# Reworked tail of the second layer: last chunk's normalisations moved onto Vector and Scalar, with a new expert item order

A Trainium2 kernel in raw Bass, reviewed for correctness before it was run.

## The reference

~~~python
import numpy as np
import jax
import jax.numpy as jnp
def _softmax(x, axis=-1):
    return jax.nn.softmax(x, axis=axis)
def _gelu(x):
    return jax.nn.gelu(x, approximate=True)
def _silu(x):
    return jax.nn.silu(x)
def _sigmoid(x):
    return jax.nn.sigmoid(x)
def _layernorm(x, axis=-1, eps=1e-05):
    m = jnp.mean(x, axis=axis, keepdims=True)
    v = jnp.var(x, axis=axis, keepdims=True)
    return (x - m) / jnp.sqrt(v + eps)
def _scatter_add(tgt, idx, src, axis=0):
    return tgt.at[idx].add(src)
def _segment_sum(src, seg, n):
    return jax.ops.segment_sum(src, seg, n)
kernel_name = 'mk_seq_preln_d1_jaxref_r8_125f78'
def setup_inputs(seed: int=0):
    np.random.seed(seed)
    _w = jnp.asarray
    def _L0_attn_setup():
        import jax, jax.numpy as jnp
        import numpy as np
        B, S, DM = (2, 256, 128)
        H, D = (16, 64)
        def _rel_pos_enc(seq_len: int, dim: int) -> jnp.ndarray:
            positions = jnp.arange(seq_len, dtype=jnp.float32)[:, None]
            div_term = jnp.exp(jnp.arange(0, dim, 2, dtype=jnp.float32) * -(np.log(10000.0) / dim))
            pe = jnp.zeros((seq_len, dim), dtype=jnp.float32)
            pe = pe.at[:, 0::2].set(jnp.sin(positions * div_term))
            pe = pe.at[:, 1::2].set(jnp.cos(positions * div_term))
            return pe
        key = jax.random.key(seed)
        k1, k2, k3 = jax.random.split(key, 3)
        x = jax.random.normal(k1, (B, S, DM), dtype=jnp.float32)
        W_qkv = jax.random.normal(k2, (DM, 3 * H * D), dtype=jnp.float32) / np.sqrt(DM)
        b_qkv = jnp.zeros((3 * H * D,), dtype=jnp.float32)
        W_out = jax.random.normal(k3, (H * D, DM), dtype=jnp.float32) / np.sqrt(H * D)
        b_out = jnp.zeros((DM,), dtype=jnp.float32)
        return {'x': x, 'W_qkv': W_qkv, 'b_qkv': b_qkv, 'W_out': W_out, 'b_out': b_out}
    _L0_attn_in = _L0_attn_setup()
    def _L0_ffn_setup():
        import jax, jax.numpy as jnp
        import numpy as np
        D_MODEL = 128
        N_HEAD = 16
        HEAD_DIM = D_MODEL // N_HEAD
        D_FF = 512
        N_EXPERTS = 4
        EPS = 1e-05
        def _layer_norm(x, gamma, beta):
            mu = jnp.mean(x, axis=-1, keepdims=True)
            var = jnp.mean((x - mu) ** 2, axis=-1, keepdims=True)
            return (x - mu) / jnp.sqrt(var + EPS) * gamma + beta
        key = jax.random.key(seed)
        ks = jax.random.split(key, 20)
        f32 = jnp.float32
        sc = 1.0 / np.sqrt(D_MODEL)
        scf = 1.0 / np.sqrt(D_FF)
        return {'src': jax.random.normal(ks[0], (4, 64, D_MODEL), f32), 'Wq': jax.random.normal(ks[1], (D_MODEL, D_MODEL), f32) * sc, 'bq': jnp.zeros((D_MODEL,), f32), 'Wk': jax.random.normal(ks[2], (D_MODEL, D_MODEL), f32) * sc, 'bk': jnp.zeros((D_MODEL,), f32), 'Wv': jax.random.normal(ks[3], (D_MODEL, D_MODEL), f32) * sc, 'bv': jnp.zeros((D_MODEL,), f32), 'Wo': jax.random.normal(ks[4], (D_MODEL, D_MODEL), f32) * sc, 'bo': jnp.zeros((D_MODEL,), f32), 'router_w': jax.random.normal(ks[5], (D_MODEL, 1), f32) * 0.05, 'router_b': jnp.zeros((1,), f32), 'W1': jax.random.normal(ks[6], (N_EXPERTS, D_MODEL, D_FF), f32) * sc, 'b1': jnp.zeros((N_EXPERTS, D_FF), f32), 'W2': jax.random.normal(ks[7], (N_EXPERTS, D_FF, D_MODEL), f32) * scf, 'b2': jnp.zeros((N_EXPERTS, D_MODEL), f32), 'ln1_g': jnp.ones((D_MODEL,), f32), 'ln1_b': jnp.zeros((D_MODEL,), f32), 'ln2_g': jnp.ones((D_MODEL,), f32), 'ln2_b': jnp.zeros((D_MODEL,), f32)}
    _L0_ffn_in = _L0_ffn_setup()
    _d = {'L0_attn_x': _L0_attn_in['x'], 'L0_attn_W_qkv': _L0_attn_in['W_qkv'], 'L0_attn_b_qkv': _L0_attn_in['b_qkv'], 'L0_attn_W_out': _L0_attn_in['W_out'], 'L0_attn_b_out': _L0_attn_in['b_out'], 'L0_ffn_Wq': _L0_ffn_in['Wq'], 'L0_ffn_bq': _L0_ffn_in['bq'], 'L0_ffn_Wk': _L0_ffn_in['Wk'], 'L0_ffn_bk': _L0_ffn_in['bk'], 'L0_ffn_Wv': _L0_ffn_in['Wv'], 'L0_ffn_bv': _L0_ffn_in['bv'], 'L0_ffn_Wo': _L0_ffn_in['Wo'], 'L0_ffn_bo': _L0_ffn_in['bo'], 'L0_ffn_router_w': _L0_ffn_in['router_w'], 'L0_ffn_router_b': _L0_ffn_in['router_b'], 'L0_ffn_W1': _L0_ffn_in['W1'], 'L0_ffn_b1': _L0_ffn_in['b1'], 'L0_ffn_W2': _L0_ffn_in['W2'], 'L0_ffn_b2': _L0_ffn_in['b2'], 'L0_ffn_ln1_g': _L0_ffn_in['ln1_g'], 'L0_ffn_ln1_b': _L0_ffn_in['ln1_b'], 'L0_ffn_ln2_g': _L0_ffn_in['ln2_g'], 'L0_ffn_ln2_b': _L0_ffn_in['ln2_b']}
    _x0 = _d['L0_attn_x']
    _d['L0_attn_x'] = jax.random.normal(jax.random.fold_in(jax.random.key(seed), 1), (1, 2048, 128), dtype=_x0.dtype)
    del _x0
    return _d
def reference(L0_attn_x, L0_attn_W_qkv, L0_attn_b_qkv, L0_attn_W_out, L0_attn_b_out, L0_ffn_Wq, L0_ffn_bq, L0_ffn_Wk, L0_ffn_bk, L0_ffn_Wv, L0_ffn_bv, L0_ffn_Wo, L0_ffn_bo, L0_ffn_router_w, L0_ffn_router_b, L0_ffn_W1, L0_ffn_b1, L0_ffn_W2, L0_ffn_b2, L0_ffn_ln1_g, L0_ffn_ln1_b, L0_ffn_ln2_g, L0_ffn_ln2_b):
    def _L0_attn_ref(x, W_qkv, b_qkv, W_out, b_out):
        import jax, jax.numpy as jnp
        import numpy as np
        B, S, DM = (2, 256, 128)
        H, D = (16, 64)
        def _rel_pos_enc(seq_len: int, dim: int) -> jnp.ndarray:
            positions = jnp.arange(seq_len, dtype=jnp.float32)[:, None]
            div_term = jnp.exp(jnp.arange(0, dim, 2, dtype=jnp.float32) * -(np.log(10000.0) / dim))
            pe = jnp.zeros((seq_len, dim), dtype=jnp.float32)
            pe = pe.at[:, 0::2].set(jnp.sin(positions * div_term))
            pe = pe.at[:, 1::2].set(jnp.cos(positions * div_term))
            return pe
        b, s, _ = x.shape
        qkv = x @ W_qkv + b_qkv
        qkv = qkv.reshape(b, s, 3, H, D)
        q, k, v = (qkv[:, :, 0], qkv[:, :, 1], qkv[:, :, 2])
        pos_enc = _rel_pos_enc(s, D)
        k = k + pos_enc[None, :, None, :]
        scale = jnp.sqrt(jnp.asarray(D, dtype=x.dtype))
        scores = jnp.einsum('bqhd,bkhd->bhqk', q, k) / scale
        attn = jax.nn.softmax(scores, axis=-1)
        out = jnp.einsum('bhqk,bkhd->bqhd', attn, v)
        out = out.reshape(b, s, H * D)
        return out @ W_out + b_out
    def _L0_ffn_ref(src, Wq, bq, Wk, bk, Wv, bv, Wo, bo, router_w, router_b, W1, b1, W2, b2, ln1_g, ln1_b, ln2_g, ln2_b):
        import jax, jax.numpy as jnp
        import numpy as np
        D_MODEL = 128
        N_HEAD = 16
        HEAD_DIM = D_MODEL // N_HEAD
        D_FF = 512
        N_EXPERTS = 4
        EPS = 1e-05
        def _layer_norm(x, gamma, beta):
            mu = jnp.mean(x, axis=-1, keepdims=True)
            var = jnp.mean((x - mu) ** 2, axis=-1, keepdims=True)
            return (x - mu) / jnp.sqrt(var + EPS) * gamma + beta
        B, T, _ = src.shape
        q = (src @ Wq + bq).reshape(B, T, N_HEAD, HEAD_DIM)
        k = (src @ Wk + bk).reshape(B, T, N_HEAD, HEAD_DIM)
        v = (src @ Wv + bv).reshape(B, T, N_HEAD, HEAD_DIM)
        scale = HEAD_DIM ** (-0.5)
        scores = jnp.einsum('bqhd,bkhd->bhqk', q, k) * scale
        probs = jax.nn.softmax(scores, axis=-1)
        attn = jnp.einsum('bhqk,bkhd->bqhd', probs, v).reshape(B, T, D_MODEL)
        attn = attn @ Wo + bo
        x = _layer_norm(src + attn, ln1_g, ln1_b)
        keys = (x @ router_w + router_b)[..., 0]
        expert_idx = jnp.remainder(jnp.floor(keys).astype(jnp.int32), N_EXPERTS)
        ff_out = jnp.zeros_like(x)
        for e in range(N_EXPERTS):
            h = jax.nn.relu(x @ W1[e] + b1[e])
            y = h @ W2[e] + b2[e]
            ff_out = ff_out + jnp.where((expert_idx == e)[..., None], y, 0.0)
        return _layer_norm(x + ff_out, ln2_g, ln2_b)
    x = L0_attn_x
    x = x + _L0_attn_ref(_layernorm(x, axis=-1), L0_attn_W_qkv, L0_attn_b_qkv, L0_attn_W_out, L0_attn_b_out)
    x = x + _L0_ffn_ref(_layernorm(x, axis=-1), L0_ffn_Wq, L0_ffn_bq, L0_ffn_Wk, L0_ffn_bk, L0_ffn_Wv, L0_ffn_bv, L0_ffn_Wo, L0_ffn_bo, L0_ffn_router_w, L0_ffn_router_b, L0_ffn_W1, L0_ffn_b1, L0_ffn_W2, L0_ffn_b2, L0_ffn_ln1_g, L0_ffn_ln1_b, L0_ffn_ln2_g, L0_ffn_ln2_b)
    return x
_drawn_inputs = setup_inputs
def setup_inputs(seed=0):
    import zlib
    import numpy as np
    out = dict(_drawn_inputs(seed))
    spreads = {'L0_attn_b_qkv': (0.0, 0.1),
     'L0_attn_b_out': (0.0, 0.1),
     'L0_ffn_bq': (0.0, 0.411),
     'L0_ffn_bk': (0.0, 0.8),
     'L0_ffn_bv': (0.0, 0.1),
     'L0_ffn_bo': (0.0, 0.1),
     'L0_ffn_b1': (0.0, 0.269),
     'L0_ffn_b2': (0.0, 0.1),
     'L0_ffn_ln1_g': (1.0, 0.2),
     'L0_ffn_ln1_b': (0.0, 0.1),
     'L0_ffn_ln2_g': (1.0, 0.2),
     'L0_ffn_ln2_b': (0.0, 0.1)}
    factors = {}
    for name, (base, spread) in spreads.items():
        noise = np.random.default_rng([zlib.crc32(name.encode()), seed]).standard_normal(out[name].shape)
        drawn = base * np.exp(spread * noise) if base else spread * noise
        out[name] = jnp.asarray(drawn.astype(out[name].dtype))
    for name, factor in factors.items():
        out[name] = (out[name] * factor).astype(out[name].dtype)
    return out
~~~

## The kernel before

This version passed the check below.

Parts that the change does not touch are left out, as marked.

~~~python
from contextlib import ExitStack
import numpy as np
import concourse.bass as bass
from concourse import mybir
F32 = mybir.dt.float32
F32R = mybir.dt.float32r
I32 = mybir.dt.int32
ACT = mybir.ActivationFunctionType
ALU = mybir.AluOpType
AX = mybir.AxisListType
S = 2048
DM = 128
NT = S // 128
CW = 512
NC = S // CW
QT = CW // 128
EPS = 1e-5
H1, D1 = 16, 64
PAIRS = H1 // 2
CHUNKS1 = PAIRS * NC
LAST1 = CHUNKS1 - 1
STEPS1 = NT // 2
SCALE1 = D1 ** -0.5
SLOTS1 = 8
POOL_ADDS = 11
DVE_ADDS = 4
LAST_POOL_ADDS = 7
LAST_DVE_ADDS = 7
H2, D2 = 16, 8
GROUPS = H2 // 4
# ... lines 31 to 33 left out
VW = 16
MROW = 3 * D2
E, FF = 4, 512
FT = FF // 128
# ... lines 38 to 40 left out
RING = 3
COUPLES = [(q, kc) for kc in range(NC) for q in range(QT)]
# ... lines 43 to 111 left out
SPLIT_BY_DVE = [("K2", 0, 3)]
EARLY2 = STEPS2 - MAX2_STEPS
def tiles2(n, t):
    to = n + 1 if t < MAX2_STEPS else n + 2
    q, kc = divmod((t + EARLY2) % STEPS2, NC)
    if to >= BLOCKS2:
        return [], []
    return [(to, h, q, kc) for h in (2, 3)], [(to, h, q, kc) for h in (0, 1)]
def experts(c):
    items = [("h", c, 0, f) for f in range(FT)]
    for e in range(E):
        for q in range(QT):
            items.append(("yo", c, e, q))
            if e + 1 < E:
                items.append(("h", c, e + 1, q))
    return items
FF_STEPS = (2, 4, 5, 6, 7, 8, 9, 10, 11, 13, 14)
def items2(n, t):
    c, g = divmod(n, GROUPS)
    items = []
    if n < 2:
        if n == 0 and t in (3, 6):
            items.append(("V2", {3: 2, 6: 3}[t]))
        if t in (5, 7, 8, 9):
            items.append(("K2", n + 2, (5, 7, 8, 9).index(t)))
    if t == 1 and n > 0:
        items.append(("o", n - 1))
    if t == 4 and n + 2 < BLOCKS2:
        items.append(("Q2", n + 2))
    if t == MAX2_STEPS and n + 1 < BLOCKS2:
        items.append(("fin2", n + 1))
    if c > 0:
        if g == 0:
            items += {5: [("ot", c - 1)], 7: [("wo", c - 1)], 14: [("xt", c - 1)], 15: [("rk", c - 1)]}.get(t, [])
        elif t in FF_STEPS:
            k = FF_STEPS.index(t) + len(FF_STEPS) * (g - 1)
            items += experts(c - 1)[k:k + 1]
    return items
def start2():
    def tiles(kc):
        return [("max2", 0, h, q, kc) for q in range(QT) for h in (2, 3, 0, 1)]
    early = [("max2", 1, h, 0, kc) for kc in range(NC) for h in (2, 3, 0, 1)]
    return ([("sums", LAST1)] + tiles(2)[:6] + [("y", LAST1)] + tiles(2)[6:] + [("T2", 3), ("K2", 0, 3)] + early[:4]
            + tiles(3) + early[4:8] + [("fin2", 0), ("K2", 1, 3)] + early[8:])
def end2():
    c = NC - 1
    return [("o", BLOCKS2 - 1), ("ot", c), ("wo", c), ("xt", c), ("rk", c)] + experts(c)
def uses2():
    uses = start2()
    for n in range(BLOCKS2):
        for t in range(STEPS2):
            for couple in tiles2(n, t):
                uses += [("max2", *x) for x in couple]
            uses += items2(n, t)
    return uses + end2()
USES = uses1() + uses2()
USE = {key: n for n, key in enumerate(USES)}
assert len(USE) == len(USES)
assert all(("h", c, e, f) in USE and ("yo", c, e, f) in USE for c in range(NC) for e in range(E) for f in range(FT))
def build(nc, x, w_pairs, wout_pairs, bqk_pairs, bv_pairs, b_out, pos, wqk_groups, wv2, bqk_groups, bv2,
          parts, w_o, b_o, router_w, router_b, w1, b1, w2, b2, ln1_g, ln1_b, ln2_g, ln2_b, identity, out):
    ctx = ExitStack()
    with ctx:
        def sb(name, shape, dt=F32):
            return ctx.enter_context(nc.sbuf_tensor(name, shape, dt))
        def sem(name):
            return ctx.enter_context(nc.semaphore(name))
# ... lines 179 to 218 left out
        rs = sb("rs", [128, 16])
        halves = sb("halves", [128, QT])
        lnv = sb("lnv", [128, 3 * NC, 5, QT])
        stats = sb("stats", [128, NT, 6])
        credit = stats[:].rearrange("p t n -> p (t n)")
        mv = sb("mv", [128, NT, 2])
        std = sb("std", [128, NT])
        rstd = sb("rstd", [128, NT])
        prob_flat = prob[:].rearrange("p s h n -> p (s h n)")
        prob2 = prob_flat[:, 0:4096].rearrange("p (a r k n) -> p a r k n", a=2, r=2, k=2)
        hid = prob_flat[:, 4096:8192].rearrange("p (a f n) -> p a f n", a=2, f=FT)
        w2_sb = sb("w2_sb", [128, E, FT, 128])
        ff = sb("ff", [128, 2, QT, DM])
        own_row = sb("own_row", [128, QT, DM])
        xn_tok = prob_flat[:, 0:2048].rearrange("p (t n) -> p t n", t=NT)
        ot = sb("ot", [128, 2, CW])
        tail_rows = sb("tail_rows", [128, 5 + E, DM])
        b1_sb = sb("b1_sb", [128, E * FT])
        rb_sb = sb("rb_sb", [128, 1])
        wo_sb = sb("wo_sb", [128, DM])
        rw_sb = sb("rw_sb", [128, 1])
        keys = sb("keys", [128, 4, NT])
        keys_i = sb("keys_i", [128, NT], I32)
        mask = sb("mask", [128, E, NT])
        sc = [ctx.enter_context(nc.psum_tensor(f"scores{h}", [128, 2, CW], F32)) for h in range(2)]
        acc_o = ctx.enter_context(nc.psum_tensor("acc_o", [128, CW], F32))
        ring = [ctx.enter_context(nc.psum_tensor(f"ring{n}", [128, CW], F32)) for n in range(RING)]
# ... lines 246 to 256 left out
        qh_ready, kh_ready, kl_ready = sem("qh_ready"), sem("kh_ready"), sem("kl_ready")
        blank = sem("blank")
        ld2, w1_ld, ld3 = sem("ld2"), sem("w1_ld"), sem("ld3")
        stats2, rstd_ready, s_ready, x1b_ready, s_row = sem("stats2"), sem("rstd_ready"), sem("s_ready"), sem("x1b_ready"), sem("s_row")
        v2_ones, q2_ready, rounded_ready = sem("v2_ones"), sem("q2_ready"), sem("rounded_ready")
        k2_ready = [sem(f"k2_ready{g}") for g in range(GROUPS)]
        sc2_ready = [sem(f"sc2_ready{u}") for u in range(2)]
        exp2_done = [sem(f"exp2_done{u}") for u in range(2)]
        pv2_done, o2_copied, rs2_ready = sem("pv2_done"), sem("o2_copied"), sem("rs2_ready")
        mx2_ready, m2_dma = sem("mx2_ready"), sem("m2_dma")
        pool_own = sem("pool_own")
        stats3, stats4, rstd3, rstd4 = sem("stats3"), sem("stats4"), sem("rstd3"), sem("rstd4")
        x_ready, mask_ready, ff_ready = sem("x_ready"), sem("mask_ready"), sem("ff_ready")
        out_ready, out_dma = sem("out_ready"), [sem(f"out_dma{a}") for a in range(2)]
        def bank_of(key):
            return USE[key] % RING
        def nth(key):
            return USE[key] // RING + 1
        def wait_full(engine, key):
            engine.wait_ge(full[bank_of(key)], nth(key))
        def wait_free(engine, key):
            engine.wait_ge(free[bank_of(key)], nth(key))
        def pool_adds(T):
            return POOL_ADDS * (T // NT) + max(T % NT, 1)
        def dve_adds(T):
            return DVE_ADDS * (T // NT) + T % NT - POOL_ADDS
        block = ctx.enter_context(nc.Block())
        @block.tensor
        def _(pe):
# ... lines 286 to 370 left out
            def sums(k):
                pe.wait_ge(dve_acc, DVE_ADDS * (k + 1) if k < LAST1 else DVE_ADDS * k + LAST_DVE_ADDS)
                bank = begin(("sums", k))
                if k == LAST1:
# ... lines 375 to 380 left out
            def y(k):
                bank = begin(("y", k))
                for q in range(QT):
                    pe.wait_ge(onorm_ready, k + 1 if k < LAST1 else k + 1 + q)
                    last = nc.tensor.matmul(bank[:, q * 128:(q + 1) * 128], onorm[:, q * 128:(q + 1) * 128],
                                            wout_sb[:, k // NC, :], start=True, stop=True)
# ... lines 387 to 455 left out
            def values2(T):
# ... lines 457 to 464 left out
                for u in range(2):
                    pe.wait_ge(exp2_done[u], T + 1)
                    for i in range(2):
                        h = 2 * u + i
                        last = nc.tensor.matmul(acc_o[32 * h:32 * h + VW, :], v2[:, t, 4 * (n % GROUPS) + h, :],
                                                prob2[:, u, T % 2, i, :], start=(t == 0), stop=(t == NT - 1))
                last.then_inc(pv2_done, 1)
            def o_rows(n):
                pe.wait_ge(o2_copied, n + 1)
# ... lines 474 to 483 left out
            def o_proj(c):
                wait_free(pe, ("ot", c))
                bank = begin(("wo", c))
                for q in range(QT):
# ... lines 488 to 490 left out
            def x_turn(c):
                pe.wait_ge(x_ready, c + 1)
                bank = begin(("xt", c))
                for q in range(QT):
                    last = nc.tensor.transpose(bank[:, q * 128:(q + 1) * 128], s_sb[:, c * QT + q, :], ident[:])
                end(last, ("xt", c))
            def router(c):
                wait_free(pe, ("xt", c))
                bank = begin(("rk", c))
                for q in range(QT):
# ... lines 501 to 503 left out
            def hidden(c, e, f):
                wait_free(pe, ("xt", c))
                pe.wait_ge(w1_ld, 16)
                bank = begin(("h", c, e, f))
# ... lines 508 to 564 left out
            for k in range(CHUNKS1):
                for j in range(STEPS1):
                    for n in range(2):
                        T = NT * k + 2 * (j + 1) + n
# ... lines 569 to 587 left out
            for n in range(BLOCKS2):
                for t in range(STEPS2):
                    T = STEPS2 * n + t
# ... lines 591 to 601 left out
        def _(act):
            def deviation(n):
                act.wait_ge(var_ready, n)
                nc.scalar.activation(std[:], std[:], ACT.Sqrt).then_inc(std_ready, 1)
            def v_copy(p, b):
                wait_full(act, ("V", p, b))
                nc.scalar.activation(v1[:, p % 2, b * QT:(b + 1) * QT, :], ring[bank_of(("V", p, b))][:]
                                     .rearrange("p (t n) -> p t n", t=QT), ACT.Copy).then_inc(free[bank_of(("V", p, b))], 1)
            def sums_copy(k):
                wait_full(act, ("sums", k))
                if k > 0:
                    act.wait_ge(rec_ready, QT * k)
                nc.scalar.activation(ssum[:], ring[bank_of(("sums", k))][:], ACT.Copy).then_inc(free[bank_of(("sums", k))], 1)
            def exps(T):
                act.wait_ge(sc_ready[T % 2], 2 * (T // 2) + 2)
                if T >= SLOTS1:
                    old = T - SLOTS1
                    act.wait_ge(pv_done, old // 2 + 1)
                    if old % NT <= POOL_ADDS:
                        act.wait_ge(pool_acc, pool_adds(old))
                    else:
                        act.wait_ge(dve_acc, dve_adds(old))
                nc.scalar.activation(prob[:, T % SLOTS1, :, :], sc[T % 2][:, :, :], ACT.Exp, scale=SCALE1).then_inc(exp_done, 1)
            def copy_o1(k):
                act.wait_ge(pv_done, STEPS1 * (k + 1))
                if k > 0:
                    act.wait_ge(onorm_ready, k)
                nc.scalar.activation(oraw[:, 0, :], acc_o[:], ACT.Copy).then_inc(o_copied, 1)
            def exps2(T, u):
                act.wait_ge(sc2_ready[u], 2 * (T + 1))
                if T >= 2:
                    act.wait_ge(pv2_done, T - 1)
                nc.scalar.activation(prob2[:, u, T % 2, :, :], sc[u][:, :, :], ACT.Exp, scale=SCALE2).then_inc(exp2_done[u], 1)
            def copy_o2(n):
                act.wait_ge(pv2_done, STEPS2 * (n + 1))
                if n >= 2:
                    wait_full(act, ("o", n - 2))
                nc.scalar.activation(oraw[:, n % 2, :], acc_o[:], ACT.Copy).then_inc(o2_copied, 1)
            def copy_side(key, to, bank):
                wait_full(act, key)
                nc.scalar.activation(to, bank, ACT.Copy).then_inc(free[bank_of(key)], 1)
            def item2(it):
                kind = it[0]
                bank = ring[bank_of(it)]
                if kind == "V2":
                    b = it[1]
                    copy_side(it, v2[:, b * QT:(b + 1) * QT, :, 0:D2], bank[:].rearrange("p (t h n) -> p t h n", t=QT, h=H2))
                elif it == ("T2", NC - 1):
                    copy_side(it, xnt[:, it[1] * CW:(it[1] + 1) * CW], bank[:])
                elif kind == "ot":
                    copy_side(it, ot[:, it[1] % 2, :], bank[:])
                elif kind == "xt":
                    copy_side(it, xnt[:, it[1] * CW:(it[1] + 1) * CW], bank[:])
                elif kind == "h":
                    c, e, f = it[1:]
                    wait_full(act, it)
                    if E * c + e >= 2:
                        wait_full(act, ("yo", *divmod(E * c + e - 2, E), QT - 1))
                    nc.scalar.activation(hid[:, e % 2, f, :], bank[:], ACT.Relu,
                                         bias=b1_sb[:, e * FT + f:e * FT + f + 1]).then_inc(free[bank_of(it)], 1)
# ... lines 662 to 667 left out
            for k in range(CHUNKS1):
                for j in range(STEPS1):
                    for n in range(2):
                        T = NT * k + 2 * (j + 1) + n
# ... lines 672 to 680 left out
                copy_o1(k)
            act.wait_ge(ld3, 16 * LOADS3)
            for it in start2():
                item2(it)
            exps2(0, 0)
            exps2(0, 1)
            for n in range(BLOCKS2):
                for t in range(STEPS2):
                    T = STEPS2 * n + t + 1
                    if T < STEPS2 * BLOCKS2:
                        exps2(T, 0)
                        exps2(T, 1)
                    for it in items2(n, t):
                        item2(it)
                copy_o2(n)
            for it in end2():
                item2(it)
        @block.gpsimd
        def _(pool):
            def split_keys(p, b):
                n = NC * p + b
                wait_free(pool, ("K", p, b))
                cols = slice(b * CW, (b + 1) * CW)
                nc.gpsimd.tensor_tensor(khi[:, p % 2, cols], kf[:], zero[:].to_broadcast([128, CW]), ALU.subtract).then_inc(kh_ready, 1)
                pool.wait_ge(kh_ready, n + 1)
                nc.gpsimd.tensor_tensor(klo[:, p % 2, cols], kf[:], khi[:, p % 2, cols].bitcast(F32),
                                        ALU.subtract).then_inc(kl_ready, 1)
            def add(T):
                k, t = T // NT, T % NT
                pool.wait_ge(exp_done, T + 1)
                if t == 1:
                    if k >= 2:
                        wait_full(pool, ("sums", k - 2))
                    nc.gpsimd.tensor_tensor(accp[:, k % 2], prob[:, (T - 1) % SLOTS1], prob[:, T % SLOTS1], ALU.add).then_inc(pool_acc, 1)
                else:
                    pool.wait_ge(pool_acc, pool_adds(T) - 1)
                    nc.gpsimd.tensor_tensor(accp[:, k % 2], accp[:, k % 2], prob[:, T % SLOTS1], ALU.add).then_inc(pool_acc, 1)
            def normalise(k):
                pool.wait_ge(o_copied, k + 1)
                pool.wait_ge(rec_ready, QT * (k + 1))
                if k > 0:
                    wait_full(pool, ("y", k - 1))
                nc.gpsimd.tensor_tensor(onorm[:], oraw[:, 0, :], rec[:], ALU.mult).then_inc(onorm_ready, 1)
            own = [0]
            def link(ins):
                own[0] += 1
                ins.then_inc(pool_own, 1)
                pool.wait_ge(pool_own, own[0])
            def tokens_of(tensor, c):
                return tensor[:, c * QT:(c + 1) * QT, :]
            def all_tokens(row):
                return tail_rows[:, row:row + 1, :].to_broadcast([128, QT, DM])
            def deviations(stage, c, measured, ready):
                v = lnv[:, NC * stage + c]
                pool.wait_ge(measured, c + 1)
                link(nc.gpsimd.tensor_scalar(v[:, 0, :], mv[:, c * QT:(c + 1) * QT, 1], EPS, None, ALU.add))
                link(nc.gpsimd.tensor_tensor(v[:, 1, :], v[:, 0, :], halves[:], ALU.pow))
                link(nc.gpsimd.tensor_tensor(v[:, 2, :], v[:, 1, :], v[:, 1, :], ALU.mult))
                link(nc.gpsimd.tensor_tensor(v[:, 2, :], v[:, 2, :], v[:, 0, :], ALU.mult))
                link(nc.gpsimd.tensor_scalar(v[:, 3, :], v[:, 2, :], -0.5, 1.5, ALU.mult, ALU.add))
                nc.gpsimd.tensor_tensor(v[:, 4, :], v[:, 1, :], v[:, 3, :], ALU.mult).then_inc(ready, 1)
            def split2(key, to, part, n, ready):
                wait_free(pool, key)
                if n > 0:
                    pool.wait_ge(rounded_ready, n)
                nc.gpsimd.tensor_scalar(rounded[:], kf[:], parts_sb[:, part:part + 1], None, ALU.mult).then_inc(rounded_ready, 1)
                pool.wait_ge(rounded_ready, n + 1)
                nc.gpsimd.tensor_tensor(to, kf[:], rounded[:].bitcast(F32), ALU.subtract).then_inc(ready, 1)
            order2 = [it for it in USES if it[0] in ("K2", "Q2") and it not in SPLIT_BY_DVE]
            def split_of(it):
# ... lines 751 to 756 left out
            def rows_added(c):
                wait_full(pool, ("T2", c))
                wait_free(pool, ("rows2",))
                nc.gpsimd.tensor_tensor(tokens_of(s_sb, c), tokens_of(s_sb, c), all_tokens(0), ALU.add).then_inc(s_row, 1)
                nc.gpsimd.tensor_tensor(tokens_of(x1, c), tokens_of(x1, c), all_tokens(4), ALU.add).then_inc(x1b_ready, 1)
            def normalised3(c):
                deviations(1, c, stats3, rstd3)
                pool.wait_ge(rstd3, c + 1)
                v = lnv[:, NC + c]
                for q in range(QT):
# ... lines 767 to 770 left out
                link(nc.gpsimd.tensor_tensor(tokens_of(s_sb, c), tokens_of(s_sb, c), all_tokens(1), ALU.mult))
                nc.gpsimd.tensor_tensor(tokens_of(s_sb, c), tokens_of(s_sb, c), all_tokens(2), ALU.add).then_inc(x_ready, 1)
            def expert_rows(c):
                pool.wait_ge(mask_ready, c + 1)
                if c >= 2:
                    pool.wait_ge(out_dma[c % 2], 16 * (c // 2))
                for e in range(E):
                    for q in range(QT):
                        t = c * QT + q
                        last = nc.gpsimd.tensor_scalar(own_row[:, q, :], tail_rows[:, 5 + e, :], mask[:, e, t:t + 1], None, ALU.mult)
                    link(last)
                    last = nc.gpsimd.tensor_tensor(ff[:, c % 2], ff[:, c % 2] if e else tokens_of(s_sb, c), own_row[:], ALU.add)
                    if e < E - 1:
                        link(last)
                last.then_inc(ff_ready, 1)
            def normalised4(c):
                deviations(2, c, stats4, rstd4)
                pool.wait_ge(rstd4, c + 1)
                v = lnv[:, 2 * NC + c]
                for q in range(QT):
                    t = c * QT + q
                    last = nc.gpsimd.tensor_scalar(ff[:, c % 2, q, :], ff[:, c % 2, q, :], mv[:, t, 0:1], v[:, 4, q:q + 1],
                                                   ALU.subtract, ALU.mult)
                link(last)
                link(nc.gpsimd.tensor_tensor(ff[:, c % 2], ff[:, c % 2], all_tokens(3), ALU.mult))
                nc.gpsimd.tensor_tensor(ff[:, c % 2], ff[:, c % 2], tokens_of(x1, c), ALU.add).then_inc(out_ready, 1)
            nc.gpsimd.memset(mrow[:].rearrange("p a n -> p (a n)").bitcast(F32), 0.0).then_inc(blank, 1)
            nc.gpsimd.memset(onesw[:].bitcast(F32), 0.0).then_inc(blank, 1)
            pool.wait_ge(blank, 2)
            for h in range(2):
                nc.gpsimd.memset(onesw[64 * h:64 * h + 1, :].bitcast(F32), 1.0).then_inc(blank, 1)
                pool.wait_ge(blank, 3 + h)
            for b in range(NC):
                split_keys(0, b)
# ... lines 805 to 808 left out
            for k in range(CHUNKS1):
                if k == CHUNKS1 - 2:
                    pool.wait_ge(pv_done, STEPS1 * (CHUNKS1 - NC))
                    nc.gpsimd.memset(v2[:, 0:NT // 2, :, D2:D2 + 1].rearrange("p t h n -> p (t h) n"), 1.0).then_inc(v2_ones, 1)
                for t in range(1, (POOL_ADDS if k < LAST1 else LAST_POOL_ADDS) + 1):
                    add(NT * k + t)
# ... lines 815 to 832 left out
            late(LAST1, 7)
            pool.wait_ge(pv_done, STEPS1 * CHUNKS1)
            nc.gpsimd.memset(v2[:, NT // 2:NT, :, D2:D2 + 1].rearrange("p t h n -> p (t h) n"), 1.0).then_inc(v2_ones, 1)
            deviations(0, 3, stats2, rstd_ready)
            for it in start2():
# ... lines 838 to 841 left out
            for n in range(BLOCKS2):
                c, g = divmod(n, GROUPS)
                for t in range(STEPS2):
                    if c > 1 and g == 0 and t == 2:
                        normalised4(c - 2)
                    for it in items2(n, t):
                        if it[0] in ("K2", "Q2"):
                            split_of(it)
                        elif it[0] == "wo":
                            normalised3(c - 1)
                        elif it[0] == "rk":
                            expert_rows(c - 1)
            normalised4(NC - 2)
            deviations(1, NC - 1, stats3, rstd3)
            expert_rows(NC - 1)
            deviations(2, NC - 1, stats4, rstd4)
        @block.sync
        def _(sp):
            x_t = x.rearrange("(t p) n -> p t n", p=128)
            sp.dma_start(x1[:], x_t).then_inc(ld, 16)
            sp.dma_start(ident[:], identity).then_inc(ld, 16)
            sp.dma_start(w_all[:, 0, :], w_pairs[0]).then_inc(pair0_dma, 16)
            sp.dma_start(bqk_all[:], bqk_pairs).then_inc(pair0_dma, 16)
            sp.dma_start(pos_sb[:], pos).then_inc(ld, 16)
            sp.dma_start(row_sb[:], b_out[None, :].to_broadcast([128, DM])).then_inc(ld, 16)
            sp.dma_start(wout_sb[:], wout_pairs.rearrange("a k n -> k a n")).then_inc(pairs_dma, 16)
            sp.dma_start(bv_all[:], bv_pairs).then_inc(pairs_dma, 16)
            sp.dma_start(w_all[:, 1:PAIRS, :], w_pairs[1:PAIRS].rearrange("a k n -> k a n")).then_inc(pairs_dma, 16)
# ... lines 870 to 877 left out
            for n, src in enumerate((b_o, ln1_g, ln1_b, ln2_g, ln2_b)):
                sp.dma_start(tail_rows[:, n, :], src[None, :].to_broadcast([128, DM])).then_inc(ld3, 16)
            for e in range(E):
                sp.dma_start(tail_rows[:, 5 + e, :], b2[e:e + 1, :].to_broadcast([128, DM])).then_inc(ld3, 16)
                sp.dma_start(w2_sb[:, e], w2[e].rearrange("(f k) n -> k f n", k=128)).then_inc(ld3, 16)
            sp.dma_start(rb_sb[:], router_b[None, :].to_broadcast([128, 1])).then_inc(ld3, 16)
            for k in range(CHUNKS1):
                wait_free(sp, ("fin", k))
# ... lines 886 to 892 left out
            def store(c):
                sp.wait_ge(out_ready, c + 1)
                sp.dma_start(out_t[:, c * QT:(c + 1) * QT, :], ff[:, c % 2]).then_inc(out_dma[c % 2], 16)
            for n in range(BLOCKS2):
                wait_free(sp, ("fin2", n))
# ... lines 898 to 904 left out
            for a in range(2):
                sp.wait_ge(out_dma[a], 16 * NC // 2)
        @block.vector
        def _(dve):
# ... lines 909 to 913 left out
            def statistics(src):
# ... lines 915 to 919 left out
                link(last)
            def norm(n, dst, src, affine=None):
                statistics(src)
                nc.vector.tensor_scalar(std[:], mv[:, :, 1], EPS, None, ALU.add).then_inc(var_ready, 1)
                dve.wait_ge(std_ready, n)
                link(nc.vector.reciprocal(rstd[:], std[:]))
# ... lines 926 to 935 left out
            def open_(key):
                wait_full(dve, key)
                return ring[bank_of(key)]
            def done(last, key):
                last.then_inc(free[bank_of(key)], 1)
            def tokens1(c):
                bank = open_(("T", c))
                done(nc.vector.tensor_copy(xnt[:, c * CW:(c + 1) * CW], bank[:]), ("T", c))
            def q_proj(k):
                p, c = k // NC, k % NC
                bank = open_(("Q", k))
                bias = bqk_all[:, p, 0:1]
                nc.vector.tensor_scalar(qhi[:, c, :], bank[:], bias, None, ALU.add).then_inc(qh_ready, 1)
                dve.wait_ge(qh_ready, k + 1)
                done(nc.vector.scalar_tensor_tensor(qlo[:, c, :], bank[:], bias, qhi[:, c, :].bitcast(F32),
# ... lines 951 to 977 left out
            def rows1():
                bank = open_(("rows",))
                done(nc.vector.tensor_tensor(row_sb[:], row_sb[:], bank[:, 0:DM], ALU.add), ("rows",))
                wait_free(dve, ("rows",))
                nc.vector.tensor_tensor(x1[:], x1[:], row_sb[:].rearrange("p (a n) -> p a n", a=1)
                                        .to_broadcast([128, NT, DM]), ALU.add).then_inc(row_ready, 1)
            def add(T):
                k = T // NT
# ... lines 986 to 991 left out
            def reciprocals(k, q):
# ... lines 993 to 995 left out
                cols = slice(q * 128, (q + 1) * 128)
                nc.vector.reciprocal(rec[:, cols], ssum[:, cols]).then_inc(rec_ready, 1)
            def y(k):
                c = k % NC
# ... lines 1000 to 1026 left out
            dve.wait_ge(ld, 16 * LOADS1)
            norm(1, xn_tok, x1).then_inc(tokens_ready, 1)
            dve.wait_ge(pair0_dma, 32)
            for it in start1():
                item1(it)
            def tile_stats(c, src):
                for q in range(QT):
                    last = nc.vector.bn_stats(stats[:, c * QT + q, :], src[:, q, :])
# ... lines 1035 to 1037 left out
                return last
            def chunk_of(tensor, c):
                return tensor[:, c * QT:(c + 1) * QT, :]
            def all_tokens2(row):
                return tail_rows[:, row:row + 1, :].to_broadcast([128, QT, DM])
            def norm2(c):
# ... lines 1044 to 1052 left out
            def plus_bias(key, bias):
                n = order2.index(key)
                bank = open_(key)
                if n > 0:
                    before = order2[n - 1]
                    if before[0] == "K2":
                        dve.wait_ge(k2_ready[before[1]], before[2] + 1)
                    else:
                        dve.wait_ge(q2_ready, before[1] + 1)
                done(nc.vector.tensor_scalar(kf[:], bank[:], bias, None, ALU.add), key)
                if key in SPLIT_BY_DVE:
# ... lines 1064 to 1066 left out
                    nc.vector.tensor_tensor(k_all[:, KEYS2[g], b * CW:(b + 1) * CW], kf[:], rounded[:].bitcast(F32),
                                            ALU.subtract).then_inc(k2_ready[g], 1)
            order2 = [it for it in USES if it[0] in ("K2", "Q2")]
            def max2(n, h, q, kc):
# ... lines 1071 to 1087 left out
            def o_rows(n):
# ... lines 1089 to 1091 left out
                inverse = rs[:].rearrange("p (t h a) -> p t h a", t=QT, h=4)
                if n > 0:
                    wait_free(dve, ("o", n - 1))
                nc.vector.reciprocal(inverse, rows[:, :, :, D2:D2 + 1]).then_inc(rs2_ready, 1)
                dve.wait_ge(rs2_ready, n + 1)
                done(nc.vector.tensor_tensor(chunk_of(o2, c)[:, :, 32 * g:32 * g + 32].rearrange("p t (h n) -> p t h n", h=4),
                                             rows[:, :, :, 0:D2], inverse.to_broadcast([128, QT, 4, D2]), ALU.mult), ("o", n))
            def o_proj(c):
                dve.wait_ge(s_row, c + 1)
                bank = open_(("wo", c))
                done(nc.vector.tensor_tensor(chunk_of(s_sb, c), chunk_of(s_sb, c), bank[:].rearrange("p (t n) -> p t n", t=QT),
                                             ALU.add), ("wo", c))
                wait_free(dve, ("wo", c))
                tile_stats(c, chunk_of(s_sb, c)).then_inc(stats3, 1)
            def floor(dst, src, tmp, c):
                ints = keys_i[:, c * QT:(c + 1) * QT]
                link(nc.vector.tensor_copy(ints, src))
                link(nc.vector.tensor_copy(dst, ints))
                link(nc.vector.tensor_tensor(tmp, dst, src, ALU.is_gt))
                link(nc.vector.tensor_tensor(dst, dst, tmp, ALU.subtract))
            def router(c):
                key, whole, quarter, tmp = (keys[:, r, c * QT:(c + 1) * QT] for r in range(4))
                bank = open_(("rk", c))
                done(nc.vector.tensor_scalar(key, bank[:, 0:QT], rb_sb[:, 0:1], None, ALU.add), ("rk", c))
                wait_free(dve, ("rk", c))
                floor(whole, key, tmp, c)
                link(nc.vector.tensor_scalar(key, whole, 1.0 / E, None, ALU.mult))
                floor(quarter, key, tmp, c)
                link(nc.vector.scalar_tensor_tensor(key, quarter, -float(E), whole, ALU.mult, ALU.add))
                for e in range(E):
                    last = nc.vector.tensor_scalar(mask[:, e, c * QT:(c + 1) * QT], key, float(e), None, ALU.is_equal)
                last.then_inc(mask_ready, 1)
            def expert_out(c, e, q):
                t = c * QT + q
                bank = open_(("yo", c, e, q))
                if e == 0:
                    dve.wait_ge(ff_ready, c + 1)
                else:
                    wait_free(dve, ("yo", c, e - 1, q))
                done(nc.vector.scalar_tensor_tensor(ff[:, c % 2, q, :], bank[:, 0:DM], mask[:, e, t:t + 1], ff[:, c % 2, q, :],
                                                    ALU.mult, ALU.add), ("yo", c, e, q))
                if (e, q) == (E - 1, QT - 1):
                    for n in range(QT):
                        wait_free(dve, ("yo", c, e, n))
                    tile_stats(c, ff[:, c % 2]).then_inc(stats4, 1)
            def normalised3(c):
                dve.wait_ge(rstd3, c + 1)
                for q in range(QT):
                    t = c * QT + q
                    last = nc.vector.tensor_scalar(s_sb[:, t, :], s_sb[:, t, :], mv[:, t, 0:1], lnv[:, NC + c, 4, q:q + 1],
                                                   ALU.subtract, ALU.mult)
                link(last)
                link(nc.vector.tensor_tensor(chunk_of(s_sb, c), chunk_of(s_sb, c), all_tokens2(1), ALU.mult))
                nc.vector.tensor_tensor(chunk_of(s_sb, c), chunk_of(s_sb, c), all_tokens2(2), ALU.add).then_inc(x_ready, 1)
            def normalised4(c):
                dve.wait_ge(out_ready, c)
                dve.wait_ge(rstd4, c + 1)
                dve.wait_ge(x1b_ready, NC)
                for q in range(QT):
                    t = c * QT + q
                    last = nc.vector.tensor_scalar(ff[:, c % 2, q, :], ff[:, c % 2, q, :], mv[:, t, 0:1],
                                                   lnv[:, 2 * NC + c, 4, q:q + 1], ALU.subtract, ALU.mult)
                link(last)
                link(nc.vector.tensor_tensor(ff[:, c % 2], ff[:, c % 2], all_tokens2(3), ALU.mult))
                nc.vector.tensor_tensor(ff[:, c % 2], ff[:, c % 2], chunk_of(x1, c), ALU.add).then_inc(out_ready, 1)
            def item2(it):
                kind = it[0]
                if kind == "rows2":
                    rows2()
                elif kind == "y":
                    y(it[1])
                elif kind == "T2" and it[1] < NC - 1:
                    tokens2(it[1])
                elif kind == "Q2":
                    plus_bias(it, bqk_sb[:, it[1] % GROUPS, 0:1])
                elif kind == "K2":
                    plus_bias(it, bqk_sb[:, it[1], 1:2])
# ... lines 1169 to 1180 left out
            def stats_of(c):
                wait_free(dve, ("y", CHUNKS1 - NC + c))
                tile_stats(c, chunk_of(x1, c)).then_inc(stats2, 1)
            def add_apart(T):
                dve.wait_ge(exp_done, T + 1)
# ... lines 1186 to 1230 left out
            for q in range(QT):
# ... lines 1232 to 1236 left out
                else:
                    link(last)
                nc.vector.tensor_tensor(onorm[:, cols], oraw[:, 0, cols], rec[:, cols], ALU.mult).then_inc(onorm_ready, 1)
            for it in start2():
                if it == ("fin2", 0):
# ... lines 1242 to 1261 left out
def positions():
# ... lines 1263 to 1268 left out
    return np.ascontiguousarray(np.tile(pe.T, (2, 1)))
# ... lines 1270 to 1275 left out
def kernel(**inputs):
# ... lines 1277 to 1307 left out
    handles = {k: nc.dram_tensor(k, v.shape, mybir.dt.from_np(v.dtype), kind="ExternalInput").ap() for k, v in arrays.items()}
    out = nc.dram_tensor("out", [S, DM], F32, kind="ExternalOutput").ap()
# ... lines 1310 to 1313 left out
~~~

## The change

The change shortens the serial tail after the last attention block. For the last chunk, both layer norms run on the Vector engine with the square root on Scalar, whose table is warmed beforehand, so the slow Pool power chain drops out. The expert outputs start from the normalised rows at once, while Pool sums the masked expert biases into a spare part of `prob` that is added before the last expert. Hidden-layer matmuls are issued one place earlier, so that PE has work while Scalar and Vector drain the ring.

~~~diff
--- before.py
+++ after.py
@@ -120,11 +120,11 @@
 def experts(c):
     items = [("h", c, 0, f) for f in range(FT)]
     for e in range(E):
         for q in range(QT):
-            items.append(("yo", c, e, q))
             if e + 1 < E:
                 items.append(("h", c, e + 1, q))
+            items.append(("yo", c, e, q))
     return items
 FF_STEPS = (2, 4, 5, 6, 7, 8, 9, 10, 11, 13, 14)
 def items2(n, t):
     c, g = divmod(n, GROUPS)
@@ -154,9 +154,9 @@
     return ([("sums", LAST1)] + tiles(2)[:6] + [("y", LAST1)] + tiles(2)[6:] + [("T2", 3), ("K2", 0, 3)] + early[:4]
             + tiles(3) + early[4:8] + [("fin2", 0), ("K2", 1, 3)] + early[8:])
 def end2():
     c = NC - 1
-    return [("o", BLOCKS2 - 1), ("ot", c), ("wo", c), ("xt", c), ("rk", c)] + experts(c)
+    return [("o", BLOCKS2 - 1), ("ot", c), ("wo", c), ("xt", c)] + experts(c)[:1] + [("rk", c)] + experts(c)[1:]
 def uses2():
     uses = start2()
     for n in range(BLOCKS2):
         for t in range(STEPS2):
@@ -227,8 +227,9 @@
         prob_flat = prob[:].rearrange("p s h n -> p (s h n)")
         prob2 = prob_flat[:, 0:4096].rearrange("p (a r k n) -> p a r k n", a=2, r=2, k=2)
         hid = prob_flat[:, 4096:8192].rearrange("p (a f n) -> p a f n", a=2, f=FT)
         w2_sb = sb("w2_sb", [128, E, FT, 128])
+        own_sum = prob_flat[:, 0:QT * DM].rearrange("p (t n) -> p t n", t=QT)
         ff = sb("ff", [128, 2, QT, DM])
         own_row = sb("own_row", [128, QT, DM])
         xn_tok = prob_flat[:, 0:2048].rearrange("p (t n) -> p t n", t=NT)
         ot = sb("ot", [128, 2, CW])
@@ -266,8 +267,9 @@
         mx2_ready, m2_dma = sem("mx2_ready"), sem("m2_dma")
         pool_own = sem("pool_own")
         stats3, stats4, rstd3, rstd4 = sem("stats3"), sem("stats4"), sem("rstd3"), sem("rstd4")
         x_ready, mask_ready, ff_ready = sem("x_ready"), sem("mask_ready"), sem("ff_ready")
+        own_added, tail_var, tail_std = sem("own_added"), sem("tail_var"), sem("tail_std")
         out_ready, out_dma = sem("out_ready"), [sem(f"out_dma{a}") for a in range(2)]
         def bank_of(key):
             return USE[key] % RING
         def nth(key):
@@ -636,8 +638,12 @@
                 act.wait_ge(pv2_done, STEPS2 * (n + 1))
                 if n >= 2:
                     wait_full(act, ("o", n - 2))
                 nc.scalar.activation(oraw[:, n % 2, :], acc_o[:], ACT.Copy).then_inc(o2_copied, 1)
+            def tail_root(stage):
+                act.wait_ge(tail_var, stage)
+                v = lnv[:, NC * stage + NC - 1]
+                nc.scalar.activation(v[:, 1, :], v[:, 0, :], ACT.Sqrt).then_inc(tail_std, 1)
             def copy_side(key, to, bank):
                 wait_full(act, key)
                 nc.scalar.activation(to, bank, ACT.Copy).then_inc(free[bank_of(key)], 1)
             def item2(it):
@@ -692,10 +698,15 @@
                         exps2(T, 1)
                     for it in items2(n, t):
                         item2(it)
                 copy_o2(n)
+            act.wait_ge(rstd4, NC - 1)
+            nc.scalar.activation(lnv[:, 2 * NC + NC - 1, 2, :], lnv[:, 3 * NC - 2, 4, :], ACT.Sqrt)
             for it in end2():
                 item2(it)
+                if it[0] == "wo":
+                    tail_root(1)
+            tail_root(2)
         @block.gpsimd
         def _(pool):
             def split_keys(p, b):
                 n = NC * p + b
@@ -782,8 +793,22 @@
                     last = nc.gpsimd.tensor_tensor(ff[:, c % 2], ff[:, c % 2] if e else tokens_of(s_sb, c), own_row[:], ALU.add)
                     if e < E - 1:
                         link(last)
                 last.then_inc(ff_ready, 1)
+            def expert_rows_apart(c):
+                pool.wait_ge(pv2_done, STEPS2 * BLOCKS2)
+                pool.wait_ge(mask_ready, c + 1)
+                for e in range(E):
+                    for q in range(QT):
+                        t = c * QT + q
+                        last = nc.gpsimd.tensor_scalar((own_row if e else own_sum)[:, q, :], tail_rows[:, 5 + e, :],
+                                                       mask[:, e, t:t + 1], None, ALU.mult)
+                    link(last)
+                    if e > 0:
+                        last = nc.gpsimd.tensor_tensor(own_sum, own_sum, own_row[:], ALU.add)
+                        if e < E - 1:
+                            link(last)
+                last.then_inc(ff_ready, 1)
             def normalised4(c):
                 deviations(2, c, stats4, rstd4)
                 pool.wait_ge(rstd4, c + 1)
                 v = lnv[:, 2 * NC + c]
@@ -851,11 +876,9 @@
                             normalised3(c - 1)
                         elif it[0] == "rk":
                             expert_rows(c - 1)
             normalised4(NC - 2)
-            deviations(1, NC - 1, stats3, rstd3)
-            expert_rows(NC - 1)
-            deviations(2, NC - 1, stats4, rstd4)
+            expert_rows_apart(NC - 1)
         @block.sync
         def _(sp):
             x_t = x.rearrange("(t p) n -> p t n", p=128)
             sp.dma_start(x1[:], x_t).then_inc(ld, 16)
@@ -1100,10 +1123,11 @@
                 dve.wait_ge(s_row, c + 1)
                 bank = open_(("wo", c))
                 done(nc.vector.tensor_tensor(chunk_of(s_sb, c), chunk_of(s_sb, c), bank[:].rearrange("p (t n) -> p t n", t=QT),
                                              ALU.add), ("wo", c))
-                wait_free(dve, ("wo", c))
-                tile_stats(c, chunk_of(s_sb, c)).then_inc(stats3, 1)
+                if c < NC - 1:
+                    wait_free(dve, ("wo", c))
+                    tile_stats(c, chunk_of(s_sb, c)).then_inc(stats3, 1)
             def floor(dst, src, tmp, c):
                 ints = keys_i[:, c * QT:(c + 1) * QT]
                 link(nc.vector.tensor_copy(ints, src))
                 link(nc.vector.tensor_copy(dst, ints))
@@ -1123,38 +1147,68 @@
                 last.then_inc(mask_ready, 1)
             def expert_out(c, e, q):
                 t = c * QT + q
                 bank = open_(("yo", c, e, q))
-                if e == 0:
+                to, before = ff[:, c % 2, q, :], ff[:, c % 2, q, :]
+                if e > 0:
+                    wait_free(dve, ("yo", c, e - 1, q))
+                elif c < NC - 1:
                     dve.wait_ge(ff_ready, c + 1)
                 else:
-                    wait_free(dve, ("yo", c, e - 1, q))
-                done(nc.vector.scalar_tensor_tensor(ff[:, c % 2, q, :], bank[:, 0:DM], mask[:, e, t:t + 1], ff[:, c % 2, q, :],
-                                                    ALU.mult, ALU.add), ("yo", c, e, q))
-                if (e, q) == (E - 1, QT - 1):
+                    dve.wait_ge(out_dma[c % 2], 16 * (c // 2))
+                    before = s_sb[:, t, :]
+                if (c, e, q) == (NC - 1, E - 1, 0):
+                    dve.wait_ge(own_added, 1)
+                done(nc.vector.scalar_tensor_tensor(to, bank[:, 0:DM], mask[:, e, t:t + 1], before, ALU.mult, ALU.add),
+                     ("yo", c, e, q))
+                if c < NC - 1 and (e, q) == (E - 1, QT - 1):
                     for n in range(QT):
                         wait_free(dve, ("yo", c, e, n))
                     tile_stats(c, ff[:, c % 2]).then_inc(stats4, 1)
+                elif (c, e, q) == (NC - 1, E - 2, QT - 1):
+                    dve.wait_ge(ff_ready, c + 1)
+                    for n in range(QT):
+                        wait_free(dve, ("yo", c, e, n))
+                    nc.vector.tensor_tensor(ff[:, c % 2], ff[:, c % 2], own_sum, ALU.add).then_inc(own_added, 1)
+            def variances(stage, c):
+                nc.vector.tensor_scalar(lnv[:, NC * stage + c, 0, :], mv[:, c * QT:(c + 1) * QT, 1], EPS, None,
+                                        ALU.add).then_inc(tail_var, 1)
+            def inverses(stage, c):
+                dve.wait_ge(tail_std, stage)
+                v = lnv[:, NC * stage + c]
+                link(nc.vector.reciprocal(v[:, 4, :], v[:, 1, :]))
+            def scaled_rows(c, rows, gains):
+                for q in range(QT):
+                    t = c * QT + q
+                    last = nc.vector.scalar_tensor_tensor(rows[:, q, :], rows[:, q, :], mv[:, t, 0:1], tail_rows[:, gains, :],
+                                                          ALU.subtract, ALU.mult)
+                link(last)
             def normalised3(c):
-                dve.wait_ge(rstd3, c + 1)
+                rows = chunk_of(s_sb, c)
+                wait_free(dve, ("wo", c))
+                link(tile_stats(c, rows))
+                variances(1, c)
+                scaled_rows(c, rows, 1)
+                inverses(1, c)
+                for q in range(QT):
+                    last = nc.vector.scalar_tensor_tensor(rows[:, q, :], rows[:, q, :], lnv[:, NC + c, 4, q:q + 1],
+                                                          tail_rows[:, 2, :], ALU.mult, ALU.add)
+                last.then_inc(x_ready, 1)
+            def normalised4(c):
+                rows = ff[:, c % 2]
+                for q in range(QT):
+                    wait_free(dve, ("yo", c, E - 1, q))
+                link(tile_stats(c, rows))
+                variances(2, c)
+                scaled_rows(c, rows, 3)
+                inverses(2, c)
+                dve.wait_ge(out_ready, c)
+                dve.wait_ge(x1b_ready, NC)
                 for q in range(QT):
                     t = c * QT + q
-                    last = nc.vector.tensor_scalar(s_sb[:, t, :], s_sb[:, t, :], mv[:, t, 0:1], lnv[:, NC + c, 4, q:q + 1],
-                                                   ALU.subtract, ALU.mult)
-                link(last)
-                link(nc.vector.tensor_tensor(chunk_of(s_sb, c), chunk_of(s_sb, c), all_tokens2(1), ALU.mult))
-                nc.vector.tensor_tensor(chunk_of(s_sb, c), chunk_of(s_sb, c), all_tokens2(2), ALU.add).then_inc(x_ready, 1)
-            def normalised4(c):
-                dve.wait_ge(out_ready, c)
-                dve.wait_ge(rstd4, c + 1)
-                dve.wait_ge(x1b_ready, NC)
-                for q in range(QT):
-                    t = c * QT + q
-                    last = nc.vector.tensor_scalar(ff[:, c % 2, q, :], ff[:, c % 2, q, :], mv[:, t, 0:1],
-                                                   lnv[:, 2 * NC + c, 4, q:q + 1], ALU.subtract, ALU.mult)
-                link(last)
-                link(nc.vector.tensor_tensor(ff[:, c % 2], ff[:, c % 2], all_tokens2(3), ALU.mult))
-                nc.vector.tensor_tensor(ff[:, c % 2], ff[:, c % 2], chunk_of(x1, c), ALU.add).then_inc(out_ready, 1)
+                    last = nc.vector.scalar_tensor_tensor(rows[:, q, :], rows[:, q, :], lnv[:, 2 * NC + c, 4, q:q + 1],
+                                                          x1[:, t, :], ALU.mult, ALU.add)
+                last.then_inc(out_ready, 1)
             def item2(it):
                 kind = it[0]
                 if kind == "rows2":
                     rows2()
~~~

## The check

The check is the build for the chip, then a run in the instruction-level simulator with its race detector on. The run must end, and the outputs must be finite and agree with the reference within bounds. The ways it can end:

A. it passes
B. a data race: two accesses to the same memory (SBUF, PSUM or DRAM) that nothing orders, a PSUM bank conflict among them
C. a semaphore race: a wait that different increments can meet, or an increment or clear that is not ordered with a wait and can change what the wait sees
D. deadlock or hang: instructions wait on each other for ever, whether the build finds the cycle, the simulator stops, or the run times out
E. NaN or inf turns up in an output or on the way
F. wrong values: finite, but they differ from the reference by more than the check allows
G. a read of memory that was never written or still holds another tile's data, or an access out of bounds
H. the build refuses the kernel: no space, an operand or instruction that the hardware rules do not allow, or a check of the builder such as low-precision accumulation
I. the chip stops the program with an error

## The review, before the run

**Item order and ring.** `experts` now gives h00..h03, h10, yo00, h11, yo01 and so on, still 32 items for 33 slots. Every `("h", c, e, f)` still precedes `("yo", c, e, 0)`. Scalar's `hid` guard waits for `yo(e-2, QT-1)`, which is always issued earlier. In `end2`, `h(3,0,0)` before `rk` needs only `xt` copied. No cycle found.

**New semaphores.**
- `tail_var` and `tail_std` each get two increments, against waits for 1 and 2.
- `own_added` gets one increment, against a wait for 1.
- `stats3`, `stats4`, `rstd3` and `rstd4` now stop at 3. The new `act.wait_ge(rstd4, NC - 1)` is met by Pool's `normalised4(NC - 2)`. That depends on `yo(2,3,3)` in the main loop and on nothing in `end2`.
- The Vector increment of `x_ready` to 4 no longer follows `rstd3`. PE passed `x_ready >= 3` for `xt(2)` before `wo(3)`, so it is still ordered.
- `out_ready` keeps `dve.wait_ge(out_ready, c)`.

**`own_sum`.** It covers columns 0 to 511 of `prob_flat`, which is part of `prob2`. Pool first waits `pv2_done >= STEPS2 * BLOCKS2`, so all PE reads are done. Pool links each step. Vector reads it after `ff_ready >= 4`, and `own_added` guards expert 3. Safe.

**`ff[:, 1]`.** Vector's first write waits `out_dma[1] >= 16`, which is store 1. The `s_sb` rows read as `before` are ordered through `x_ready`, `xt`, Scalar's copy, the hidden matmuls and `yo`. Safe.

**Normalisation.** `link(tile_stats(...))` orders `mv`. `scaled_rows` ends in a link, and so does the reciprocal. Row indices 1, 2 and 3 are the ln1 gain, ln1 bias and ln2 gain, and `x1` already carries the ln2 bias. `lnv` slots 7 and 11 match `NC * stage + NC - 1`. The warm-up writes `lnv[:, 11, 2, :]`, which nobody reads, from initialised data. Scalar's Sqrt without the Newton step costs some accuracy, which is harmless here.

**`mask` for the last chunk: the least trusted place.** Vector writes it in `router(3)`, whose only increment for those four writes is `last.then_inc(mask_ready, 1)`. Vector then reads `mask[:, 0, t:t+1]` as a pointer scalar in `expert_out(3, 0, q)`.

Before the change, e == 0 always did `dve.wait_ge(ff_ready, c + 1)`. Pool raised `ff_ready` only after waiting on `mask_ready`, so the mask writes were known to be complete. For c == 3 that wait is replaced by `dve.wait_ge(out_dma[c % 2], 16 * (c // 2))`, which concerns store 1 only. `ff_ready >= 4` now comes only at `yo(3,2,3)`.

Counting ring places from `o`: o 0, ot 1, wo 2, xt 0, h00 1, rk 2, h01 0, h02 1, h03 2, h10 0, yo00 1, h11 2, yo01 0, h12 1. The full count of yo00 rests on Scalar's frees and, through h03, on the free of `rk`. That free is raised by the router's first instruction, before the floors and the masks. The router's last `link` is on the `key` update, also before the masks. So nothing visible orders the mask writes before the reads in yo00 and yo01. From h12 on, the free of yo00 covers them.

Both accesses are on Vector, but program order does not help. The Trainium skill's VectorE page states that its drain does not make a same-engine read-after-write safe, and its example is a [P,1] operand read stale. The kernel treats it so everywhere else: `rs2_ready`, `wait_free(dve, ("yo", c, e - 1, q))`, and even the write-after-read wait on `("o", n - 1)`. By timing the mask is probably finished when yo00 arrives, so the values may well be right, but a race detector works from ordering. Only a wait or an explicit drain in the unshown lines would close this, and the old code had no need of one.

Chances: A 0.26, B 0.62, C 0.03, D 0.03, E 0.01, F 0.02, G 0.01, H 0.02, I 0.00.

Forecast: B

## The result

The version failed with a data race.

~~~text
RaceCondition: Single-core race (core 0)
READ(mask) without proper synchronization with prior op WRITE(mask) which is DVE instruction #2887, but this READ is only synchronized with DVE instructions through #2886.
Prior Instruction I-31125 : DVE TensorScalarPtr wait:S[dve_own]>=64 out=[dt.float32@mask_set+12:[[64, 128], [1, 4]]] in=[dt.float32@keys_set+12:[[64, 128], [1, 4]], 0] op0=AluOpType.is_equal reverse0=False op1=AluOpType.bypass reverse1=False apply_transpose=False is_tensor_scalar_addr=False is_scalar_tensor_tensor=False is_tensor_tensor_scan=False negate_second_output=False 
Current Instruction I-31131 : DVE TensorScalarPtr wait:S[out_dma1]>=16 out=[dt.float32@ff_set+512:[[1024, 128], [1, 128]]] in=[dt.float32@ring2_set:[[512, 128], [1, 128]], dt.float32@mask_set+12:[[64, 128], [1, 1]], dt.float32@pos_sb_set+1536:[[2048, 128], [1, 128]]] op0=AluOpType.mult reverse0=False op1=AluOpType.add reverse1=False apply_transpose=False is_tensor_scalar_addr=False is_scalar_tensor_tensor=True is_tensor_tensor_scan=False negate_second_output=False  update:S[free2]++1
~~~

## The repair

A later version passed the same check. Against the failing version:

~~~diff
--- before.py
+++ after.py
@@ -1148,18 +1148,19 @@
             def expert_out(c, e, q):
                 t = c * QT + q
                 bank = open_(("yo", c, e, q))
                 to, before = ff[:, c % 2, q, :], ff[:, c % 2, q, :]
                 if e > 0:
                     wait_free(dve, ("yo", c, e - 1, q))
                 elif c < NC - 1:
                     dve.wait_ge(ff_ready, c + 1)
                 else:
+                    dve.wait_ge(mask_ready, c + 1)
                     dve.wait_ge(out_dma[c % 2], 16 * (c // 2))
                     before = s_sb[:, t, :]
                 if (c, e, q) == (NC - 1, E - 1, 0):
                     dve.wait_ge(own_added, 1)
                 done(nc.vector.scalar_tensor_tensor(to, bank[:, 0:DM], mask[:, e, t:t + 1], before, ALU.mult, ALU.add),
                      ("yo", c, e, q))
                 if c < NC - 1 and (e, q) == (E - 1, QT - 1):
                     for n in range(QT):
                         wait_free(dve, ("yo", c, e, n))
~~~

## Why

The fault is in `expert_out`, in the branch for `e == 0` in the last chunk. There `dve.wait_ge(ff_ready, c + 1)` was replaced by `dve.wait_ge(out_dma[c % 2], 16 * (c // 2))`. The new wait frees the buffer `ff[:, 1]` from its earlier store. It says nothing about `mask`.

The message can be tied to the code by its offsets. `mask` is `[128, E, NT]`, so a row has 64 elements, and `mask_set+12` with four columns is e = 0, tokens 12 to 15: the first of the four mask writes of `router(3)`. The current instruction writes `ff_set+512`, which is half 1, q = 0. It reads `mask_set+12` with one column as a scalar, and its third input starts at element 1536 = 12 * 128, which is `s_sb[:, 12, :]` if `s_sb` is a view of `pos_sb`. So it is `expert_out(3, 0, 0)`, and its printed wait is `S[out_dma1]>=16`, the new one.

The mask write is DVE instruction #2887 and waits on `S[dve_own]>=64`. In code order the instruction before it is `link(nc.vector.scalar_tensor_tensor(key, quarter, -float(E), whole, ALU.mult, ALU.add))`, so #2886 fits that key update, the last instruction of `router` that Vector itself waits for. After it come four mask writes. Only the last raises a semaphore, `last.then_inc(mask_ready, 1)`, and in the lines shown nothing on Vector waited for it before this read.

The wait in `open_` for the full bank does not help in the lines shown. PE can produce `yo(3,0,0)` once the hidden tiles are done and the ring places are free. The free of `rk` is raised by the router's first instruction, before the floors and the masks. So the read is ordered only through #2886, and the write is #2887.

The old code was ordered through another engine. Pool waited `mask_ready >= c + 1`, then worked, then raised `ff_ready`. Vector's wait on `ff_ready >= c + 1` therefore also proved that the masks were written. The change moved that wait to the end of expert 2 and lost the proof for the earlier reads.

The repair adds one line, `dve.wait_ge(mask_ready, c + 1)`, in the same branch. `router` raises `mask_ready` once per chunk, so the value 4 is reached only when the last mask write of chunk 3 completes. The value is met by no other increment. The wait stands on Vector before the first read, so it covers the reads of all four experts of that chunk. It is a real ordering between writer and reader, so it cures the fault and does not merely silence the check. No other line differs between the failing and the passing version, so the check finds no fault in the new item order, the Scalar roots and the rewritten norms, nor in `own_sum` apart from the wait that was moved for it.

The evidence does not show whether the simulator's values were already right without the wait. It also does not show whether `expert_out(3, 0, 1)`, which the same reasoning exposes, would have been reported on its own (not run).

## On a chip

The missing order is real, since the Trainium skill's VectorE page says the drain after a Vector op does not make a same-engine read-after-write safe and reports a stale [P,1] scalar operand on trn2. In those measurements one intervening Vector op removed the staleness, and here three further mask writes stand between this write and this read, so wrong values on a chip look unlikely but are not excluded. No chip run of this kernel is shown.

## The review in hindsight

The review was right about both the letter and the place. The deciding step was to ask what the replaced wait had proved besides its evident purpose: `ff_ready` was raised by Pool only after `mask_ready`, so dropping it for chunk 3 left the mask reads bare.

It then closed the other possible route by counting ring places, and found that the free of `rk` is raised before the masks are written and that the router's last `link` is on the key update. The message's #2886 against #2887 agrees with that boundary. It named yo00 and yo01; the run confirms yo00 and stops there.

## What to carry to other kernels

When a change removes or moves a semaphore wait, list everything that wait proved through the engine that raised it, not only the buffer it was plainly there for. Then check each later access on the waiting engine against that list. On the Vector engine, program order alone does not order a write before a read of the same bytes, so a [P,1] scalar written by one Vector instruction needs a wait that proves its completion, or an explicit drain, before another reads it. A semaphore raised by an early instruction of a routine says nothing about the writes later in that routine.
